# A change to a kernel

A Trainium2 kernel in raw Bass. Each change is traced through the code before it is run; then its result is given, and at the end why.

## The inputs

From the reference program:

~~~python
kernel_name = 'mk_recurrent_d1_jaxref_r4_2a51d3'
~~~

The reference program's inputs, by name, type and shape:

~~~text
L0_attn_x: float32 [8, 512, 512]
L0_attn_Wq: float32 [512, 256]
L0_attn_Wk: float32 [512, 256]
L0_attn_Wkg1: float32 [512, 16]
L0_attn_Wkg2: float32 [16, 256]
L0_attn_bkg2: float32 [256]
L0_attn_Wv: float32 [512, 512]
L0_attn_Wg: float32 [512, 512]
L0_attn_bg: float32 [512]
L0_attn_Wo: float32 [512, 512]
L0_attn_ln1_w: float32 [512]
L0_attn_ln2_w: float32 [512]
L0_attn_W1: float32 [512, 1408]
L0_attn_W3: float32 [512, 1408]
L0_attn_W2: float32 [1408, 512]
L0_ffn_U: float32 [8, 512, 64]
L0_ffn_V: float32 [8, 64, 512]
L0_ffn_W1: float32 [512, 512]
L0_ffn_b1: float32 [512]
L0_ffn_W2: float32 [512, 8]
L0_ffn_b2: float32 [8]
~~~

## The kernel

This version passes the check below. Parts that the changes do not touch are left out, as marked.

~~~python
from contextlib import ExitStack
import concourse.bass as bass
from concourse import mybir
F32 = mybir.dt.float32
F32R = mybir.dt.float32r
ALU = mybir.AluOpType
ACT = mybir.ActivationFunctionType
AX = mybir.AxisListType.X
EXP_LN_SET = "natural_log_exp_and_others"
SILU_SET = "silu_and_others"
# ... lines 11 to 16 stand in the diff
    def add(self, name, per=1, ctx=None):
        assert name not in self.sems
        self.sems[name] = (ctx or self.ctx).enter_context(self.nc.semaphore(f"{self.prefix}_{name}"))
        self.per[name] = per
    def sem(self, name):
        return self.sems[name]
    def at(self, name, i, k=None):
        per = self.per[name]
        return self.sems[name], i * per + (per + (per if k is None else k))
    def at_before(self, name, i, k=None):
        per = self.per[name]
        return self.sems[name], i * per + (per if k is None else k)
    def credits(self, eng):
        for name, sem in self.sems.items():
            eng.sem_inc(sem, self.per[name])
class Regions:
    def __init__(self, counts, name, regions, order, early=()):
        self.counts, self.name, self.regions = counts, name, regions
        self.where, used = {}, [0] * len(regions)
        for n, result in enumerate(order):
# ... lines 37 to 39 left out
        for r, n in enumerate(used):
# ... lines 41 to 52 left out
    def free(self, result, i):
        return self.value("taken", result, i, 1, 0)
# ... lines 55 to 58 left out
    def taken(self, result, i):
        return self.value("taken", result, i, 0, 0)
    def taken_before(self, result, i):
        return self.value("taken", result, i, 0, 1)
def pass_over(pe, ring, results, i):
    for result in results:
        pe.wait_ge(*ring.free(result, i))
        pe.sem_inc(ring.ready_sem(result), 1)
        pe.sem_inc(ring.taken_sem(result), 1)
# ... lines 68 to 71 left out
def product3(pe, out, terms, first=True, last=True):
    end = len(terms) - 1
    for n, ((lh, ll), (rh, rl)) in enumerate(terms):
        pe.matmul(out, lh, rh, start=first and n == 0, stop=False)
        pe.matmul(out, lh, rl, start=False, stop=False)
        ins = pe.matmul(out, ll, rh, start=False, stop=last and n == end)
    return ins
def loop(eng, n, first, body, peel=False):
    loop_parts(eng, n, {None: first}, lambda i, ahead: body(i, lambda: ahead(None)), peel)
def loop_parts(eng, n, parts, body, peel=False, before=None, skip=None, first=True):
    for part, work in parts.items() if first else ():
        if before:
            before(part)
        work(0)
    if before:
        before("body")
    if peel:
        body(0, lambda part: parts[part](1))
    with eng.Fori(1 if peel else 0, n - 1) as i:
        body(i, lambda part: parts[part](i + 1))
    body(n - 1, skip or (lambda part: None))
def nothing(i):
    pass
# ... lines 95 to 129 stand in the diff
    def sb(name, shape, dt=F32):
        return ctx.enter_context(nc.sbuf_tensor("a_" + name, shape, dt))[:]
    w = {name: [sb(name + part, [P, KT, n], F32R) for part in ("hi", "lo")]
         for name, n in (("wkg1", RANK), ("wk", KD), ("wq", KD), ("wv", D), ("wg", D), ("wo", D))}
    w["wkg2"] = sb("wkg2", [P, KD], F32R)
    for name, shape in (("bkg2", [P, KD // P]), ("bg", [P, KT]), ("ln1", [P, KT]),
                        ("stage", [P, 2, D]), ("fold", [P, D // 32, 16]), ("mean", [P, D // 32])):
        w[name] = sb(name, shape)
    return w
def prepare_attention_weights(nc, ctx, pool, w, Wq, Wk, Wkg1, Wkg2, bkg2, Wv, Wg, bg, Wo, ln1_w):
    s_small, s_step = (ctx.enter_context(nc.semaphore(f"aw_{n}")) for n in ("small", "step"))
    s_load = [ctx.enter_context(nc.semaphore(f"aw_load{n}")) for n in range(2)]
    steps = [0]
    def step(ins):
        steps[0] += 1
        ins.then_inc(s_step, 1)
        pool.wait_ge(s_step, steps[0])
    step(pool.memset(w["wkg2"].bitcast(F32), 0.0))
    RANK, KD = Wkg2.shape
    small = w["stage"][0:RANK, 1, 0:KD]
    pool.dma_start(small, Wkg2).then_inc(s_small, 16)
    for dst, src in ((w["bkg2"], bkg2), (w["bg"], bg), (w["ln1"], ln1_w)):
        pool.dma_start(dst, src.rearrange("(m p) -> p m", p=P), allow_slow_non_contiguous=True).then_inc(s_small, 16)
    sources = {"wkg1": Wkg1, "wk": Wk, "wq": Wq, "wv": Wv, "wg": Wg, "wo": Wo}
    jobs = [(name, src, kt) for name, src in sources.items() for kt in range(src.shape[0] // P)]
    def load(n):
        _, src, kt = jobs[n]
        pool.dma_start(w["stage"][:, n % 2, 0:src.shape[1]], src[kt * P:(kt + 1) * P, :]).then_inc(s_load[n % 2], 16)
    load(0)
    pool.wait_ge(s_small, 64)
    for at in (0, 32):
        step(pool.tensor_copy(w["wkg2"][at:at + RANK, :], small))
    step(pool.tensor_tensor(w["wkg2"][64:64 + RANK, :], small, w["wkg2"][0:RANK, :].bitcast(F32), ALU.subtract))
    for n, (name, src, kt) in enumerate(jobs):
        if n + 1 < len(jobs):
            load(n + 1)
        cols = src.shape[1]
        s = w["stage"][:, n % 2, 0:cols]
        pool.wait_ge(s_load[n % 2], 16 * (n // 2 + 1))
        if name == "wv":
            heads = s.rearrange("p (a b) -> p a b", b=32)
            step(pool.tensor_tensor(w["fold"][:, :, 0:16], heads[:, :, 0:16], heads[:, :, 16:32], ALU.add))
            for half in (8, 4, 2, 1):
                step(pool.tensor_tensor(w["fold"][:, :, 0:half], w["fold"][:, :, 0:half],
                                        w["fold"][:, :, half:2 * half], ALU.add))
            step(pool.tensor_scalar(w["mean"], w["fold"][:, :, 0], 1.0 / 32, None, ALU.mult))
            step(pool.tensor_tensor(heads, heads, bcast(w["mean"], 2, 32), ALU.subtract))
        if name != "wo":
            step(pool.tensor_scalar(s, s, w["ln1"][:, kt:kt + 1], None, ALU.mult))
        hi, lo = (part[:, kt, 0:cols] for part in w[name])
        step(pool.tensor_copy(hi, s))
        step(pool.tensor_tensor(lo, s, hi.bitcast(F32), ALU.subtract))
def phase_f(nc, outer, background, consts, shared, x, U, V, W1, b1, W2, b2, xn_d, r1_d, gate_d):
    ident, eps = consts[0], consts[-1]
    NB, T, D = x.shape
    KT, TT = D // P, T // P
    E, R = U.shape[0], U.shape[2]
    ctx = ExitStack()
    with ctx:
        def sb(name, shape, dt=F32):
            return ctx.enter_context(nc.sbuf_tensor("f_" + name, shape, dt))[:]
        w1 = [sb(f"w1{a}", [P, KT, D], F32R) for a in ("hi", "lo")]
        vt = [sb(f"vt{a}", [P, KT, E * R], F32R) for a in ("hi", "lo")]
        ut = [sb(f"ut{a}", [P, KT, D], F32R) for a in ("hi", "lo")]
        w2 = sb("w2", [P, KT, E])
        b1_sb, b2_sb = sb("b1", [P, KT]), sb("b2", [P, E])
        xt = sb("xt", [P, TT, D])
        xn, u_in, gate = shared
        xn_hl = [sb(f"xn{a}", [P, KT, T], F32R) for a in ("hi", "lo")]
        h1 = sb("h1", [P, KT, T])
        assert T == E * R == KT * P == TT * P
        alpha = h1
        vx = alpha_b = gate
        vx_hl = [sb(f"vx{a}", [P, KT, T], F32R) for a in ("hi", "lo")]
        stats, mv = sb("stats", [P, TT, 6]), sb("mv", [P, TT, 2])
        rstd, r1 = sb("rstd", [P, TT]), sb("r1", [P, TT])
        logit, top = sb("logit", [P, TT, E]), sb("top", [P, TT])
        psum = [ctx.enter_context(nc.psum_tensor(f"f_ps{b}", [P, 512], F32))[:] for b in range(8)]
        w1_in, v_in = h1, gate
        turned = [psum[n] for n in (0, 1, 2, 7)]
        s_w1, s_v, s_u, s_small, s_turned, s_whi, s_wlo, s_next = (
            ctx.enter_context(nc.semaphore(f"fw_{n}")) for n in ("w1", "v", "u", "small", "turned", "hi", "lo", "next"))
        w1_pieces = [(w1_in[:, k, :], w1[0][:, k, :], w1[1][:, k, :]) for k in range(KT)]
        vu_pieces = [(turned[m], w[0][:, m, :], w[1][:, m, :]) for w in (vt, ut) for m in range(KT)]
# ... lines 214 to 246 stand in the diff
            def store_r1(i):
                sp.wait_ge(*count.at("r1", i))
                sp.dma_start(row(r1_d, i).rearrange("o (t p) -> p (o t)", p=P), r1,
                                                 allow_slow_non_contiguous=True).then_inc(count.sem("r1_out"), 16)
            def body(i, ahead):
                ahead("x")
                ahead("r1")
                ahead("xn")
            loop_parts(sp, NB, {"x": load, "weights": weights, "r1": store_r1, "xn": store_xn}, body)
            sp.wait_ge(*count.at("xn_out", NB - 1))
            sp.wait_ge(*count.at("r1_out", NB - 1))
            sp.dma_start(u_in, row(xn_d, 0).rearrange("o p m t -> p (o m) t")).then_inc(s_next, 16)
            sp.wait_ge(s_next, 16)
# ... lines 260 to 267 stand in the diff
                for t in range(TT):
                    dve.bn_aggr(mv[:, t, :], stats[:, t, :]).then_inc(count.sem("mv"), 1)
                dve.wait_ge(*count.at("rstd", i))
                dve.wait_ge(*count.at_before("r1_out", i))
                dve.tensor_tensor(r1, mv[:, :, 1], rstd, ALU.mult).then_inc(count.sem("m2"), 1)
                dve.wait_ge(*count.at("m2", i, 1))
                dve.tensor_tensor(r1, r1, rstd, ALU.mult).then_inc(count.sem("m2"), 1)
                for t in range(TT):
                    dve.tensor_scalar(xt[:, t, :], xt[:, t, :], mv[:, t, 0:1], rstd[:, t:t + 1],
                                                    ALU.subtract, ALU.mult).then_inc(count.sem("norm"), 1)
            def split(i):
                dve.wait_ge(*dense.ready_before(f"v{LAST}", i))
                for m in range(KT):
                    dve.wait_ge(*turn.taken(f"xn{m}", i))
                    dve.tensor_copy(xn_hl[0][:, m, :], xn[:, m, :]).then_inc(count.sem("xnhi"), 1)
                    dve.wait_ge(*count.at("xnhi", i, m + 1))
                    dve.tensor_tensor(xn_hl[1][:, m, :], xn[:, m, :],
                                                    xn_hl[0][:, m, :].bitcast(F32), ALU.subtract).then_inc(count.sem("xnlo"), 1)
            def split_weights(pieces, first):
                for n, (src, hi, lo) in enumerate(pieces, first):
                    dve.wait_ge(s_whi, n + 1)
                    dve.tensor_tensor(lo, src, hi.bitcast(F32), ALU.subtract).then_inc(s_wlo, 1)
            def w1_parts(_):
                split_weights(w1_pieces, 0)
            def vu_parts(_):
                split_weights(vu_pieces, KT)
                dve.wait_ge(s_small, 48)
            def body(i, ahead):
                ahead("norm")
                dve.wait_ge(*dense.ready("logit", i))
                lg = dense.region("logit")[:, 0:TT * E].rearrange("p (t e) -> p t e", e=E)
                dve.tensor_tensor(logit, lg, bcast(b2_sb, 1, TT), ALU.add).then_inc(dense.taken_sem("logit"), 1)
                dve.wait_ge(*dense.taken("logit", i))
                dve.tensor_reduce(top, logit, AX, ALU.max).then_inc(count.sem("softmax"), 1)
                dve.wait_ge(*count.at("softmax", i, 1))
                dve.tensor_tensor(logit, logit, bcast(top, 2, E), ALU.subtract).then_inc(count.sem("softmax"), 1)
                dve.wait_ge(*count.at("exp", i))
                dve.tensor_reduce(top, logit, AX, ALU.add).then_inc(count.sem("softmax"), 1)
                dve.wait_ge(*count.at("softmax", i, 3))
                dve.reciprocal(top, top).then_inc(count.sem("softmax"), 1)
                dve.wait_ge(*count.at("softmax", i, 4))
                dve.tensor_tensor(alpha.rearrange("p t (e r) -> p t e r", r=R), bcast(logit, 3, R),
                                                 bcast(bcast(top, 2, E), 3, R), ALU.mult).then_inc(count.sem("alpha"), 1)
                ahead("split")
                dve.wait_ge(*dense.ready_before(f"u{LAST}", i))
                for m in range(KT):
                    dve.wait_ge(*turn.taken(f"alpha{m}", i))
# ... lines 315 to 317 left out
                    dve.wait_ge(*dense.taken(f"v{m}", i))
                    dve.tensor_copy(vx_hl[0][:, m, :], vx[:, m, :]).then_inc(count.sem("vxhi"), 1)
                    dve.wait_ge(*count.at("vxhi", i, m + 1))
                    dve.tensor_tensor(vx_hl[1][:, m, :], vx[:, m, :],
                                                    vx_hl[0][:, m, :].bitcast(F32), ALU.subtract).then_inc(count.sem("vxlo"), 1)
            loop_parts(dve, NB, {"norm": norm, "w1": w1_parts, "split": split, "vu": vu_parts}, body)
        @block.scalar
        def _(act):
            def norm(i):
                act.preload_act_table_set(EXP_LN_SET)
                act.wait_ge(*count.at("mv", i))
                act.activation(rstd, mv[:, :, 1], ACT.Ln, bias=eps).then_inc(count.sem("rstd"), 1)
                act.wait_ge(*count.at("rstd", i, 1))
                act.activation(rstd, rstd, ACT.Exp, scale=-0.5).then_inc(count.sem("rstd"), 1)
                act.wait_ge(*count.at("m2", i))
                act.activation(r1, r1, ACT.Ln, bias=eps).then_inc(count.sem("r1"), 1)
                act.wait_ge(*count.at("r1", i, 1))
                act.activation(r1, r1, ACT.Exp, scale=-0.5).then_inc(count.sem("r1"), 1)
            def fill_xn(i):
                act.wait_ge(*count.at_before("xn_out", i))
                act.wait_ge(*count.at_before("xnlo", i))
# ... lines 339 to 346 stand in the diff
            def w1_parts(_):
# ... lines 348 to 358 stand in the diff
                act.activation(logit, logit, ACT.Exp).then_inc(count.sem("exp"), 1)
                ahead("xn")
                act.preload_act_table_set(SILU_SET)
                act.wait_ge(*count.at_before("gate_out", i))
                for m in range(KT):
                    act.wait_ge(*turn.ready(f"alpha{m}", i))
                    act.activation(alpha_b[:, m, :], turn.region(f"alpha{m}"), ACT.Copy).then_inc(turn.taken_sem(f"alpha{m}"), 1)
                ahead("h")
                for m in range(KT):
                    act.wait_ge(*dense.ready(f"u{m}", i))
# ... lines 369 to 389 stand in the diff
                    pe.wait_ge(*turn.free(f"xn{m}", i))
                    ps = turn.region(f"xn{m}")
                    for t in range(TT):
                        ins = pe.transpose(ps[:, t * P:(t + 1) * P], xt[:, t, m * P:(m + 1) * P], ident)
                    ins.then_inc(turn.ready_sem(f"xn{m}"), 1)
            def linear(i, name, w, src, blocks, split=None):
                for m in blocks:
                    pe.wait_ge(*dense.free(f"{name}{m}", i))
                ps = [dense.region(f"{name}{m}") for m in blocks]
                for k in range(KT):
                    if split:
                        pe.wait_ge(*count.at(split, i, k + 1))
                    for n, m in enumerate(blocks):
                        ins = product3(pe, ps[n], [(tuple(a[:, k, m * P:(m + 1) * P] for a in w),
                                                    tuple(a[:, k, :] for a in src))], first=k == 0, last=k == LAST)
# ... lines 405 to 412 stand in the diff
                pe.wait_ge(*dense.free("logit", i))
                ps = dense.region("logit")
                for m in range(KT):
                    for t in range(2 * m, min(2 * m + 2, TT)):
                        for k in range(KT):
                            ins = pe.matmul(ps[:, t * E:(t + 1) * E], h1[:, k, t * P:(t + 1) * P], w2[:, k, :],
                                            start=k == 0, stop=k == LAST)
                        if t == TT - 1:
                            ins.then_inc(dense.ready_sem("logit"), 1)
                    linear(i, "v", vt, xn_hl, (m,))
                    if m == 1:
                        ahead("xn")
                pe.wait_ge(*count.at("alpha", i))
                for m in range(KT):
                    pe.wait_ge(*turn.free(f"alpha{m}", i))
                    ps = turn.region(f"alpha{m}")
                    for t in range(TT):
                        ins = pe.transpose(ps[:, t * P:(t + 1) * P], alpha[:, t, m * P:(m + 1) * P], ident)
                    ins.then_inc(turn.ready_sem(f"alpha{m}"), 1)
                ahead("h")
# ... lines 433 to 445 stand in the diff
            loop_parts(pe, NB, parts, body, before=before, skip=skip)
        return count.at("gate_out", NB - 1)
def phase_a(nc, outer, consts, gate_stored, shared, w, xn_d, r1_d, xmid_d):
    ident, hmask, causal, avg32, _, ones, eps = consts
    NB, _, KT, T = xn_d.shape
    D = KT * P
    KD = w["wkg2"].shape[1]
    GR = KD // P
    NC = T // P
    KH, VH = 16, 32
    HG = P // KH
    QD = D // P
    HQ = P // VH
    H64, H32 = P // 2, P // 4
    ctx = ExitStack()
    with ctx:
        def sb(name, shape, dt=F32):
            return ctx.enter_context(nc.sbuf_tensor("a_" + name, shape, dt))[:]
        def pair(name, shape):
            return [sb(name + part, shape, F32R) for part in ("hi", "lo")]
# ... lines 466 to 468 left out
        xn, xa, gsilu = shared
# ... lines 470 to 478 left out
        v_tok = sb("v_tok", [P, NC, D])
# ... lines 480 to 487 left out
        psum = [ctx.enter_context(nc.psum_tensor(f"a_ps{b}", [P, 512], F32))[:] for b in range(4)]
        ps_att = [ctx.enter_context(nc.psum_tensor(f"a_att{n}", [P, 2, GR, 2, P], F32))[:] for n in range(2)]
        count = Counts(nc, ctx, "a")
        for name, per in (("xa_in", 32), ("xn_in", 16), ("xa", KT), ("xahi", KT), ("xalo", KT), ("uhi", 2),
# ... lines 492 to 495 left out
                          ("state", GR * (NC - 2)), ("first", NC - 1), ("weighing", NC),
# ... lines 497 to 501 left out
        assert GR == 2 and NC == 4
        order = [(None, ["kt0"]), ("k0", ["k0"]), (None, ["ds0", "kt1"]), ("k1", ["k1"]),
# ... lines 504 to 506 left out
                 (None, outs), ("body", [])]
        early = {part: results for part, results in order if part}
        late = {order[n + 1][0]: results for n, (part, results) in enumerate(order) if not part}
        dense = Regions(count, "dense", psum[0:3], sum((results for _, results in order), []), sum(early.values(), []))
        att = Regions(count, "att", ps_att, [f"{c}_{n}" for c in range(NC) for n in range(2)])
        mix = Regions(count, "mix", psum[3:4], list(range(NC)))
        LAST = KT - 1
        s_next = ctx.enter_context(nc.semaphore("a_next"))
        parity, s_parity = sb("parity", [P, 2]), ctx.enter_context(nc.semaphore("a_parity"))
        block = ctx.enter_context(nc.Block())
# ... lines 517 to 519 left out
        def _(sp):
            count.credits(sp)
            def load_r1(i):
                sp.dma_start(r1, row(r1_d, i).rearrange("o t -> (o t)").partition_broadcast(P)).then_inc(count.sem("xa_in"), 16)
            def load(i):
                sp.wait_ge(*count.at_before("xalo", i))
                sp.dma_start(xa, row(xn_d, i).rearrange("o p m t -> p (o m) t")).then_inc(count.sem("xa_in"), 16)
                load_r1(i)
            def body(i, ahead):
                ahead("xa")
                sp.wait_ge(*count.at_before("xmid_out", i))
                sp.dma_start(xn, row(xn_d, i).rearrange("o p m t -> p (o m) t")).then_inc(count.sem("xn_in"), 16)
            def next_phase(_):
                sp.wait_ge(*count.at("xalo", NB - 1))
                sp.dma_start(xa, row(xmid_d, 0).rearrange("o p m t -> p (o m) t")).then_inc(s_next, 16)
            sp.sem_inc(count.sem("xa_in"), 16)
            load_r1(0)
            loop_parts(sp, NB, {"xa": load}, body, skip=next_phase, first=False)
            sp.wait_ge(s_next, 16)
        @block.vector
        def _(dve):
# ... lines 541 to 552 left out
            def sum_gates(i):
# ... lines 554 to 560 left out
                for g in range(GR):
                    dve.wait_ge(*dense.taken(f"z{g}", i))
# ... lines 563 to 574 left out
            def weigh_upper(i):
                dve.wait_ge(*dense.taken(f"q{GR - 1}", i))
# ... lines 577 to 600 left out
            def clear(_):
                dve.tensor_tensor(parity, hmask[:, 0:2], hmask[:, 2:4], ALU.add).then_inc(s_parity, 1)
                dve.wait_ge(s_parity, 1)
                dve.tensor_tensor(parity, parity, hmask[:, 4:6], ALU.add).then_inc(s_parity, 1)
                dve.wait_ge(s_parity, 2)
                dve.tensor_tensor(parity, parity, hmask[:, 6:8], ALU.add).then_inc(s_parity, 1)
# ... lines 607 to 611 left out
            def body(i, ahead):
                ahead("split")
                for c in range(NC):
# ... lines 615 to 621 left out
                    if c + 1 < NC:
# ... lines 623 to 625 left out
                        for g in range(GR):
                            ins = dve.tensor_tensor(new[:, g, :].rearrange("p (h o v) -> p h o v", o=2, v=VH),
                                                    bcast(ds[:, g], 1, HG // 2),
                                                    bcast(hmask.rearrange("p (h o) -> p h o", o=2), 3, VH), ALU.mult)
                            if g == 0:
                                ins.then_inc(count.sem("first"), 1)
                        ins.then_inc(dense.taken_sem(f"ds{c}"), 1)
                        if c > 0:
                            dve.wait_ge(*count.at("first", i, c + 1))
                            dve.wait_ge(*dense.taken(f"ds{c}", i))
# ... lines 636 to 656 left out
            def gated(i, c):
                dve.wait_ge(*count.at("rn", i, c + 1))
                dve.tensor_tensor(rn, rn, oc, ALU.mult).then_inc(count.sem("og"), 1)
                dve.wait_ge(*dense.taken(f"g{LAST}", i))
# ... lines 661 to 670 left out
        def _(pool):
            def scale(i):
                pool.wait_ge(*count.at("xa_in", i))
                for m in range(KT):
                    pool.tensor_tensor(xa[:, m, :], xa[:, m, :], r1, ALU.mult).then_inc(count.sem("xa"), 1)
            def body(i, ahead):
                ahead("scale")
            loop_parts(pool, NB, {"scale": scale}, body)
        @block.scalar
        def _(act):
            def half(buf, n, part):
                return flat(buf).rearrange("p (b a t) -> p b a t", a=2, t=n // 2)[:, :, part, :]
            def split(i):
                act.wait_ge(*dense.ready_before(f"g{LAST}", i))
                for m in range(KT):
                    act.wait_ge(*count.at("xa", i, m + 1))
                    act.activation(xa_hl[0][:, m, :], xa[:, m, :], ACT.Copy).then_inc(count.sem("xahi"), 1)
            def fill(name, buf, g, scale):
                def part(i):
                    act.wait_ge(*dense.ready(f"{name}{g}", i))
                    act.activation(flat(buf[:, g * NC:(g + 1) * NC, :]),
                                                            dense.region(f"{name}{g}"), ACT.Copy, scale=scale).then_inc(dense.taken_sem(f"{name}{g}"), 1)
# ... lines 693 to 705 left out
            def value(i, c):
                act.wait_ge(*dense.ready(f"v{c}", i))
                act.activation(v_tok[:, c, :], dense.region(f"v{c}"), ACT.Copy).then_inc(dense.taken_sem(f"v{c}"), 1)
            def exponentials(i):
# ... lines 710 to 722 left out
                act.activation(last, cum[:, :, P - 1], ACT.Copy, scale=GATE_SCALE).then_inc(count.sem("bias"), 1)
                act.wait_ge(*count.at("bias", i))
                for gc in range(GR * NC):
                    ins = act.activation(khat[:, gc, :], cum[:, gc, :], ACT.Exp, scale=-GATE_SCALE,
                                         bias=last[:, gc:gc + 1])
                ins.then_inc(count.sem("ekh"), 1)
# ... lines 729 to 740 left out
            def body(i, ahead):
                ahead("split")
                for c in range(NC):
                    if c + 1 < NC:
                        act.wait_ge(*dense.ready(f"kt{c}", i))
                        act.activation(flat(kt_sb), dense.region(f"kt{c}")[:, 0:GR * P],
                                                            ACT.Copy).then_inc(dense.taken_sem(f"kt{c}"), 1)
# ... lines 748 to 756 left out
                    act.activation(flat(oc), ps, ACT.Copy).then_inc(mix.taken_sem(c), 1)
# ... lines 758 to 762 left out
                act.wait_ge(*dense.taken(f"o{LAST}", i))
                act.dma_start(row(xmid_d, i).rearrange("o p m t -> p (o m) t"), xn).then_inc(count.sem("xmid_out"), 16)
            def inverse_deviation(i, c):
# ... lines 766 to 769 left out
                act.activation(flat(rn), ps, ACT.Ln, bias=eps).then_inc(dense.taken_sem(f"var{c}"), 1)
                act.wait_ge(*dense.taken(f"var{c}", i))
                act.activation(rn, rn, ACT.Exp, scale=-0.5).then_inc(count.sem("rn"), 1)
            parts = {"split": split}
# ... lines 774 to 780 left out
        def _(pe):
            def linear(i, name, w, src, m):
                pe.wait_ge(*dense.free(f"{name}{m}", i))
                ps = dense.region(f"{name}{m}")
                product3(pe, ps, [
                    (tuple(a[:, k, m * P:(m + 1) * P] for a in w), tuple(a[:, k, :] for a in src)) for k in range(KT)]).then_inc(dense.ready_sem(f"{name}{m}"), 1)
            def weights(i, c):
# ... lines 788 to 800 left out
                for g in range(GR):
                    gc = g * NC + c
                    q64, q32, qd = qx64[:, gc], qx32[:, 2 * gc:2 * gc + 2], qxd[:, 4 * gc:4 * gc + 4]
                    for s, at, keys, q in ((0, H64, lv64, q64), (H32, H64, lv64, q64), (H64, H64 + H32, lv32, q32[:, 1]),
# ... lines 805 to 807 left out
                        for strip in range(4):
                            ins = block_product(strip, g, s, at, keys, q)
                            if g == GR - 1 and (s, at) == (0, 0) and strip == 1:
                                ins.then_inc(att.ready_sem(f"{c}_0"), 1)
                ins.then_inc(att.ready_sem(f"{c}_1"), 1)
            def variance(i, c):
# ... lines 814 to 816 left out
                pe.matmul(ps, avg32, flat(sq), start=True, stop=True).then_inc(dense.ready_sem(f"var{c}"), 1)
            def keys(i):
                pe.wait_ge(*dense.free("k0", i))
                ps = dense.region("k0")
                for k in range(KT):
                    pe.wait_ge(*count.at("xalo", i, k + 1))
                    ins = product3(pe, ps, [(tuple(a[:, k, 0:P] for a in wk), tuple(a[:, k, :] for a in xa_hl))],
                                   first=k == 0, last=k == LAST)
                ins.then_inc(dense.ready_sem("k0"), 1)
# ... lines 826 to 830 left out
            def key_gates(i):
                pe.wait_ge(*dense.taken("u", i))
# ... lines 833 to 845 left out
            def body(i, ahead):
                weights(i, 0)
                for c in range(NC):
                    gcs = [g * NC + c for g in range(GR)]
                    if c + 1 < NC:
# ... lines 851 to 853 left out
                        for g in range(GR):
                            ins = pe.transpose(ps[:, g * P:(g + 1) * P], khat[:, gcs[g], :], ident)
                        ins.then_inc(dense.ready_sem(f"kt{c}"), 1)
# ... lines 857 to 859 left out
                        pe.wait_ge(*dense.taken(f"kt{c}", i))
                        pe.wait_ge(*dense.free(f"ds{c}", i))
                        ps = dense.region(f"ds{c}")
                        for g in range(GR):
                            for strip in range(4):
                                n, at = 2 * VH, H32 * strip
                                h = g * HG + 2 * strip
                                ins = pe.matmul(ps[at:at + H32, g * n:(g + 1) * n], kt_sb[:, g, at:at + H32],
                                                v_tok[:, c, h * VH:h * VH + n], start=True, stop=True,
                                                tile_position=(0, at))
                        ins.then_inc(dense.ready_sem(f"ds{c}"), 1)
# ... lines 871 to 876 left out
                    for n in range(2):
                        pe.wait_ge(*att.taken(f"{c}_{n}", i))
                    if c > 0:
                        pe.wait_ge(*count.at("mqh", i))
                    if c == 1:
                        pe.wait_ge(*dense.taken("ds0", i))
# ... lines 883 to 889 left out
                    for h in range(QD * HQ):
                        quad, j = h // HQ, h % HQ
                        strip, odd = h % HG // 2, h % 2
                        ins = pe.matmul(ps[VH * j:VH * (j + 1), quad, :], v_tok[:, c, VH * h:VH * (h + 1)],
                                        a_sb[strip // 2][:, strip % 2, h // HG, odd, :], start=c == 0, stop=True,
                                        tile_position=(0, VH * j), skip_group_check=c > 0)
                    ins.then_inc(mix.ready_sem(c), 1)
# ... lines 897 to 904 left out
            parts = {"k0": keys, "k1": lambda i: linear(i, "k", wk, xa_hl, 1),
# ... lines 906 to 911 left out
def phase_m(nc, consts, xmid_stored, shared, x, xmid_d, gate_d, W1, W3, W2, ln2_w, out):
    ident, avg_all, eps = consts[0], consts[4], consts[-1]
    NB, _, KT, T = xmid_d.shape
    D, F = W1.shape
    FT = F // P
    TT = T // P
    AHEAD = 2
    STAGES = 4
    ctx = ExitStack()
    with ctx:
        def sb(name, shape, dt=F32):
            return ctx.enter_context(nc.sbuf_tensor("m_" + name, shape, dt))[:]
        def pair(name, shape):
            return [sb(name + part, shape, F32R) for part in ("hi", "lo")]
        w1, w3 = pair("w1", [P, KT, F]), pair("w3", [P, KT, F])
# ... lines 927 to 929 left out
        xt = sb("xt", [P, TT, D])
# ... lines 931 to 936 left out
        psum = [ctx.enter_context(nc.psum_tensor(f"m_ps{b}", [P, 512], F32))[:] for b in range(8)]
        count = Counts(nc, ctx, "m")
# ... lines 939 to 945 left out
        turned = [f"t{t}" for t in range(TT)]
        dense = Regions(count, "dense", psum[1:4], late + early, early)
# ... lines 948 to 955 left out
        s_ln2 = ctx.enter_context(nc.semaphore("m_ln2"))
        s_load = [ctx.enter_context(nc.semaphore(f"m_wload{n}")) for n in range(STAGES)]
        s_scaled, s_whi, s_wlo = (ctx.enter_context(nc.semaphore(f"m_w{n}")) for n in ("scaled", "hi", "lo"))
        block = ctx.enter_context(nc.Block())
# ... lines 960 to 962 left out
        def _(sp):
            count.credits(sp)
            sp.dma_start(ln2, ln2_w.rearrange("(m p) -> p m", p=P), allow_slow_non_contiguous=True).then_inc(s_ln2, 16)
            def load(i):
                sp.wait_ge(*count.at_before("xslo", i))
                sp.dma_start(xm, row(xmid_d, i).rearrange("o p m t -> p (o m) t")).then_inc(count.sem("xm_in"), 16)
            def weights(first, end):
                for n in range(first, end):
                    src = jobs[n][0]
                    if n >= STAGES:
                        sp.wait_ge(s_wlo, n - STAGES + 1)
                    sp.dma_start(stage[n % STAGES], src).then_inc(s_load[n % STAGES], 16)
            def body(i, ahead):
                ahead("xm")
                if isinstance(i, int) and i == 0:
                    weights(STAGES, len(jobs))
                    sp.wait_ge(*xmid_stored)
                sp.wait_ge(s_wlo, len(jobs))
                sp.wait_ge(*count.at_before("y", i))
                sp.dma_start(xres, row(xmid_d, i).rearrange("o p m t -> p (o m) t")).then_inc(count.sem("xres_in"), 16)
                sp.wait_ge(*acc.ready_before(f"t{TT - 1}", i))
                sp.dma_start(gate, row(gate_d, i).rearrange("o p m t -> p (o m) t")).then_inc(count.sem("gate_in"), 16)
                sp.wait_ge(*count.at_before("out_out", i))
                sp.dma_start(xt, row(x, i).rearrange("o (tt p) d -> p (o tt) d", p=P)).then_inc(count.sem("x_in"), 16)
                sp.wait_ge(*acc.taken(f"t{TT - 1}", i))
                sp.dma_start(row(out, i).rearrange("o (tt p) d -> p (o tt) d", p=P), xt).then_inc(count.sem("out_out"), 16)
            weights(0, STAGES)
            sp.sem_inc(count.sem("xm_in"), 16)
            loop_parts(sp, NB, {"xm": load}, body, peel=True, first=False)
            sp.wait_ge(*count.at("out_out", NB - 1))
        @block.vector
        def _(dve):
            def weights(j):
                if j >= FT:
                    return
                for n in range(3 * j, 3 * j + 3):
                    _, scale, hi, lo = jobs[n]
# ... lines 1000 to 1003 left out
                for n in range(3 * j, 3 * j + 3):
                    _, scale, hi, lo = jobs[n]
# ... lines 1006 to 1020 left out
            def hidden(i, j):
# ... lines 1022 to 1027 left out
            def body(i, ahead):
                first = isinstance(i, int) and i == 0
# ... lines 1030 to 1057 left out
            parts = {"weights0": first_weights, "scale": scale, "split": split, "weights": second_weights,
# ... lines 1059 to 1061 left out
        def _(act):
            def weights(j):
                if j >= FT:
                    return
                for n in range(3 * j, 3 * j + 3):
                    _, scale, hi, _ = jobs[n]
# ... lines 1068 to 1105 left out
            def body(i, ahead):
                first = isinstance(i, int) and i == 0
# ... lines 1108 to 1122 left out
            parts = {"squares": squares, "weights0": first_weights, "rms": rms, "weights": second_weights,
# ... lines 1124 to 1126 left out
        def _(pool):
            def add_squares(i, ahead):
                pool.wait_ge(*count.at_before("xs", i))
                pool.wait_ge(*count.at("sq", i, 2))
                pool.tensor_tensor(sq_sum, sq[0], sq[1], ALU.add).then_inc(count.sem("sqsum"), 1)
                for m in range(2, KT):
                    pool.wait_ge(*count.at("sqsum", i, m - 1))
                    pool.wait_ge(*count.at("sq", i, m + 1))
                    pool.tensor_tensor(sq_sum, sq_sum, sq[m % 2], ALU.add).then_inc(count.sem("sqsum"), 1)
            loop(pool, NB, nothing, add_squares)
        @block.tensor
        def _(pe):
# ... lines 1139 to 1143 left out
            def up(i, j, parts=(0, 1)):
                for n in parts:
# ... lines 1146 to 1149 left out
                    for k in range(KT):
# ... lines 1151 to 1156 left out
                        ins = pe.matmul(ps, wl, xh, start=False, stop=k == KT - 1)
                    ins.then_inc(dense.ready_sem(f"{ab}{j}"), 1)
            def down(i, j):
# ... lines 1160 to 1162 left out
                for m in range(KT):
# ... lines 1164 to 1170 left out
                    ins = pe.matmul(ps, ll, rh, start=False, stop=j == FT - 1)
# ... lines 1172 to 1175 left out
            def turn(i, t):
                pe.wait_ge(*acc.free(f"t{t}", i))
                ps = acc.region(f"t{t}")
                for m in range(KT):
                    pe.wait_ge(*count.at("y", i, m + 1))
                    ins = pe.transpose(ps[:, m * P:(m + 1) * P], gate[:, m, t * P:(t + 1) * P], ident)
                ins.then_inc(acc.ready_sem(f"t{t}"), 1)
            def body(i, ahead):
# ... lines 1184 to 1203 left out
            parts = {"ms": mean_square, "up0": lambda i: up(i, 0), "up1a": lambda i: up(i, 1, (0,)),
# ... lines 1205 to 1210 left out
def build(nc, x, Wq, Wk, Wkg1, Wkg2, bkg2, Wv, Wg, bg, Wo, ln1_w, ln2_w, W1, W3, W2, U, V, fW1, fb1, fW2, fb2, out):
    NB, T, D = x.shape
    KT = D // P
# ... lines 1214 to 1217 left out
    with ExitStack() as ctx:
        consts = [ctx.enter_context(nc.sbuf_tensor(n, s, F32))[:] for n, s in (
# ... lines 1220 to 1222 left out
        shared = [ctx.enter_context(nc.sbuf_tensor(n, [P, KT, T], F32))[:] for n in ("row0", "row1", "row2")]
# ... lines 1224 to 1245 left out
~~~

## The check

Each version is built for the chip and then run in the instruction-level simulator with its race detector on. The run must end, and the outputs must be finite and agree with the reference within bounds. A version can fail by a data race, a semaphore race, a deadlock, NaN or inf, wrong values, a read of memory that it has not written, or a refusal by the build. The simulator fills memory that was never written with NaN and refuses most reads of bytes that still belong to an earlier tile. The race detector takes semaphore waits and drains, with what follows from them, as order. Queue order serves between TensorE's matmuls and transposes, except in the row-tile case below; on another engine it does not order a compute instruction's write after an earlier compute instruction's read, whatever the distance. It also counts as data races, when nothing orders them, two engines on one PSUM bank and 32-partition quadrant, reads included; two matmuls from different row tiles of one tiling mode into one bank and quadrant; and two Pool instructions in which different Q7 cores both read or both write the same 16 partitions, the cores being counted from each operand's start partition. A wait on an engine's compute instruction covers its earlier compute instructions. Most reads of SBUF or PSUM bytes last written under another tensor's name are refused, padding included.

## Change 1, to the kernel above

~~~diff
--- before.py
+++ after.py
@@ -11,6 +11,7 @@
 P = 128
 EPS = 1e-5
 GATE_SCALE = 1.0 / 16.0
+FIRST_CONSTANTS = 3
 class Counts:
     def __init__(self, nc, ctx, prefix):
         self.nc, self.ctx, self.prefix, self.sems, self.per = nc, ctx, prefix, {}, {}
@@ -95,35 +96,33 @@
 def row(dram, i):
     return dram[bass.ds(i, 1)]
 def make_constants(nc, consts, D):
-    with ExitStack() as ctx:
-        s_fill = ctx.enter_context(nc.semaphore("s_fill"))
-        block = ctx.enter_context(nc.Block())
-        ident, hmask, causal, avg32, avg_all, ones, eps = consts
-        @block.gpsimd
-        def _(pool):
-            n = 0
-            def step(ins):
-                nonlocal n
-                n += 1
-                ins.then_inc(s_fill, 1)
-                pool.wait_ge(s_fill, n)
-            def select(ap, op, base, pattern, cm, fill):
-                step(pool.affine_select(out=ap, in_=ap, compare_op=op, fill=fill, base=base,
-                                        pattern=pattern, channel_multiplier=cm))
-            step(pool.memset(ident, 0.0))
-            select(ident, ALU.not_equal, 0, [[-1, P]], 1, 1.0)
-            step(pool.memset(hmask, 1.0))
-            select(hmask, ALU.is_ge, 0, [[-16, 8]], 1, 0.0)
-            select(hmask, ALU.is_ge, 15, [[16, 8]], -1, 0.0)
-            step(pool.memset(causal, 1.0))
-            select(causal, ALU.is_ge, 0, [[1, P]], -1, 0.0)
-            step(pool.memset(avg32, 1.0 / 32))
-            a = avg32.rearrange("p (a b) -> p a b", b=32)
-            select(a, ALU.is_ge, 0, [[-32, 4], [0, 32]], 1, 0.0)
-            select(a, ALU.is_ge, 31, [[32, 4], [0, 32]], -1, 0.0)
-            step(pool.memset(avg_all, 1.0 / D))
-            step(pool.memset(eps, EPS))
-            step(pool.memset(ones, 1.0))
+    pass
+def fill_constants(pool, consts, D, s_fill):
+    ident, hmask, causal, avg32, avg_all, ones, eps = consts
+    n = 0
+    def step(ins):
+        nonlocal n
+        n += 1
+        ins.then_inc(s_fill, 1)
+        pool.wait_ge(s_fill, n)
+    def select(ap, op, base, pattern, cm, fill):
+        step(pool.affine_select(out=ap, in_=ap, compare_op=op, fill=fill, base=base,
+                                pattern=pattern, channel_multiplier=cm))
+    step(pool.memset(ident, 0.0))
+    select(ident, ALU.not_equal, 0, [[-1, P]], 1, 1.0)
+    step(pool.memset(eps, EPS))
+    assert n == FIRST_CONSTANTS
+    step(pool.memset(hmask, 1.0))
+    select(hmask, ALU.is_ge, 0, [[-16, 8]], 1, 0.0)
+    select(hmask, ALU.is_ge, 15, [[16, 8]], -1, 0.0)
+    step(pool.memset(causal, 1.0))
+    select(causal, ALU.is_ge, 0, [[1, P]], -1, 0.0)
+    step(pool.memset(avg32, 1.0 / 32))
+    a = avg32.rearrange("p (a b) -> p a b", b=32)
+    select(a, ALU.is_ge, 0, [[-32, 4], [0, 32]], 1, 0.0)
+    select(a, ALU.is_ge, 31, [[32, 4], [0, 32]], -1, 0.0)
+    step(pool.memset(avg_all, 1.0 / D))
+    step(pool.memset(ones, 1.0))
 def flat(ap):
     return ap.rearrange("p a b -> p (a b)")
 def attention_weights(nc, ctx, KT, D, KD, RANK):
@@ -214,33 +213,37 @@
         count = Counts(nc, ctx, "f")
         for name, per in (("stats", TT), ("mv", TT), ("rstd", 2), ("m2", 2), ("r1", 2), ("norm", TT),
                           ("xnhi", KT), ("xnlo", KT), ("softmax", 4), ("exp", 1), ("alpha", 1), ("vxhi", KT),
-                          ("vxlo", KT), ("x_in", 16), ("xn_out", 16), ("r1_out", 16)):
+                          ("vxlo", KT), ("xn_out", 16), ("r1_out", 16),
+                          *((f"x_in{t}", 16) for t in range(TT))):
             count.add(name, per)
         count.add("gate_out", 16, outer)
         xn_parts, alphas, hs, vs, us = ([f"{n}{m}" for m in range(KT)] for n in ("xn", "alpha", "h", "v", "u"))
         turn = Regions(count, "turn", psum[0:3], xn_parts + alphas, xn_parts)
         dense = Regions(count, "dense", psum[3:8], ["logit"] + vs + hs + us, hs)
         LAST = KT - 1
+        s_fill = ctx.enter_context(nc.semaphore("f_fill"))
         block = ctx.enter_context(nc.Block())
         @block.gpsimd
         def _(pool):
+            fill_constants(pool, consts, D, s_fill)
             background(ctx, pool)
         @block.sync
         def _(sp):
             count.credits(sp)
             def load(i):
                 sp.wait_ge(*turn.ready_before(f"xn{LAST}", i))
-                sp.dma_start(xt, row(x, i).rearrange("o (tt p) d -> p (o tt) d", p=P)).then_inc(count.sem("x_in"), 16)
+                for t in range(TT):
+                    sp.dma_start(xt[:, t, :], row(x, i)[:, t * P:(t + 1) * P, :].rearrange("o p d -> p (o d)")).then_inc(count.sem(f"x_in{t}"), 16)
             def weights(_):
                 sp.dma_start(w1_in, W1.rearrange("(k p) n -> p k n", p=P)).then_inc(s_w1, 16)
+                sp.dma_start(v_in, V.rearrange("(m a) r d -> (a r) m d", a=P // R)).then_inc(s_v, 16)
                 sp.dma_start(b1_sb, b1.rearrange("(kt p) -> p kt", p=P),
                              allow_slow_non_contiguous=True).then_inc(s_small, 16)
                 sp.dma_start(w2, W2.rearrange("(kt p) e -> p kt e", p=P)).then_inc(s_small, 16)
-                sp.dma_start(b2_sb, b2.partition_broadcast(P)).then_inc(s_small, 16)
-                sp.dma_start(v_in, V.rearrange("(m a) r d -> (a r) m d", a=P // R)).then_inc(s_v, 16)
                 for m in range(KT):
                     sp.dma_start(u_in[:, m, :].rearrange("p (k r) -> p k r", r=R),
                                  U[:, m * P:(m + 1) * P, :].rearrange("k p r -> p k r")).then_inc(s_u, 16)
+                sp.dma_start(b2_sb, b2.partition_broadcast(P)).then_inc(s_small, 16)
             def store_xn(i):
                 sp.wait_ge(*turn.taken(f"xn{LAST}", i))
                 sp.dma_start(row(xn_d, i).rearrange("o p m t -> p (o m) t"), xn).then_inc(count.sem("xn_out"), 16)
@@ -260,8 +263,8 @@
         @block.vector
         def _(dve):
             def norm(i):
-                dve.wait_ge(*count.at("x_in", i))
                 for t in range(TT):
+                    dve.wait_ge(*count.at(f"x_in{t}", i))
                     dve.bn_stats(stats[:, t, :], xt[:, t, :]).then_inc(count.sem("stats"), 1)
                 dve.wait_ge(*count.at("stats", i))
                 dve.memset(top, 0.0)
@@ -339,8 +342,16 @@
                 for m in range(KT):
                     act.wait_ge(*turn.ready(f"xn{m}", i))
                     act.activation(xn[:, m, :], turn.region(f"xn{m}"), ACT.Copy).then_inc(turn.taken_sem(f"xn{m}"), 1)
+            def split_turned(n):
+                act.wait_ge(s_turned, n + 1)
+                src, hi, lo = vu_pieces[n]
+                act.activation(hi, src, ACT.Copy).then_inc(s_whi, 1)
             def hidden(i):
-                for m in range(KT):
+                first = isinstance(i, int) and i == 0
+                for m in range(KT):
+                    if first and m in (1, KT - 1):
+                        for n in range(KT if m > 1 else 0, 2 * KT if m > 1 else KT):
+                            split_turned(n)
                     act.wait_ge(*dense.ready(f"h{m}", i))
                     act.activation(h1[:, m, :], dense.region(f"h{m}"), ACT.Relu,
                                                        bias=b1_sb[:, m:m + 1]).then_inc(dense.taken_sem(f"h{m}"), 1)
@@ -348,11 +359,7 @@
                 act.wait_ge(s_w1, 16)
                 for src, hi, lo in w1_pieces:
                     act.activation(hi, src, ACT.Copy).then_inc(s_whi, 1)
-                act.wait_ge(s_small, 48)
-            def vu_parts(_):
-                for n, (src, hi, lo) in enumerate(vu_pieces):
-                    act.wait_ge(s_turned, n + 1)
-                    act.activation(hi, src, ACT.Copy).then_inc(s_whi, 1)
+                act.wait_ge(s_small, 16)
             def body(i, ahead):
                 ahead("norm")
                 act.wait_ge(*count.at("softmax", i, 2))
@@ -369,21 +376,19 @@
                     act.activation(gate[:, m, :], dense.region(f"u{m}"), ACT.Silu).then_inc(dense.taken_sem(f"u{m}"), 1)
                 act.wait_ge(*dense.taken(f"u{LAST}", i))
                 act.dma_start(row(gate_d, i).rearrange("o p m t -> p (o m) t"), gate).then_inc(count.sem("gate_out"), 16)
-            loop_parts(act, NB, {"norm": norm, "w1": w1_parts, "xn": fill_xn, "h": hidden, "vu": vu_parts},
-                       body)
+            act.wait_ge(s_fill, FIRST_CONSTANTS)
+            loop_parts(act, NB, {"norm": norm, "w1": w1_parts, "xn": fill_xn, "h": hidden}, body)
         @block.tensor
         def _(pe):
-            def turn_weights(_):
-                pe.wait_ge(*turn.taken(f"xn{LAST}", 0))
-                for w, (s_in, need, src) in enumerate(((s_v, 16, v_in), (s_u, 16 * KT, u_in))):
-                    pe.wait_ge(s_in, need)
-                    for m in range(KT):
-                        if w > 0:
-                            pe.wait_ge(s_wlo, KT + m + 1)
-                        for k in range(KT):
-                            ins = pe.transpose(turned[m][:, k * P:(k + 1) * P], src[:, k, m * P:(m + 1) * P], ident)
-                        ins.then_inc(s_turned, 1)
-                pe.wait_ge(s_wlo, KT + len(vu_pieces))
+            def turn_weights(w):
+                s_in, need, src = ((s_v, 16, v_in), (s_u, 16 * KT, u_in))[w]
+                pe.wait_ge(s_in, need)
+                for m in range(KT):
+                    if w > 0:
+                        pe.wait_ge(s_wlo, KT + m + 1)
+                    for k in range(KT):
+                        ins = pe.transpose(turned[m][:, k * P:(k + 1) * P], src[:, k, m * P:(m + 1) * P], ident)
+                    ins.then_inc(s_turned, 1)
             def turn_row(i):
                 pe.wait_ge(*count.at("norm", i))
                 for m in range(KT):
@@ -405,8 +410,16 @@
                         if k == LAST:
                             ins.then_inc(dense.ready_sem(f"{name}{m}"), 1)
             def hidden(i):
+                first = isinstance(i, int) and i == 0
                 linear(i, "h", w1, xn_hl, (0,), "xnlo")
                 for m in range(1, KT):
+                    if first and m == 1:
+                        pe.wait_ge(*turn.taken(f"xn{LAST}", 0))
+                        turn_weights(0)
+                    if first and m == LAST:
+                        turn_weights(1)
+                        pass_over(pe, dense, us, -1)
+                        pass_over(pe, turn, alphas, -1)
                     linear(i, "h", w1, xn_hl, (m,))
             def body(i, ahead):
                 pe.wait_ge(*dense.taken(f"h{LAST}", i))
@@ -433,13 +446,16 @@
                 linear(i, "u", ut, vx_hl, (0,), "vxlo")
                 for m in range(1, KT):
                     linear(i, "u", ut, vx_hl, (m,))
-            parts = {"xn": turn_row, "h": hidden, "vu": turn_weights}
+            parts = {"xn": turn_row, "h": hidden}
             def before(part):
+                if part == "xn":
+                    pass_over(pe, dense, ["logit"] + vs, -1)
+                    pe.wait_ge(s_fill, FIRST_CONSTANTS)
                 if part == "h":
                     pe.wait_ge(s_wlo, KT)
-                    pass_over(pe, turn, alphas, -1)
-                if part in ("h", "body"):
-                    pass_over(pe, dense, {"h": ["logit"] + vs, "body": us}[part], -1)
+                if part == "body":
+                    pe.wait_ge(s_wlo, KT + len(vu_pieces))
+                    pe.wait_ge(s_small, 48)
             def skip(part):
                 slots, results = {"xn": (turn, xn_parts), "h": (dense, hs)}[part]
                 pass_over(pe, slots, results, NB)
~~~

### Trace

1. The hunks in order.
 - `FIRST_CONSTANTS = 3`: a semaphore threshold.
 - `make_constants`: emptied. Its fills move to `fill_constants`, with `eps` placed third, on `f_fill`.
 - `phase_f` counts: `x_in` becomes one `x_in{t}` per token tile. `f_fill` is added, and Pool fills before `background`.
 - SP: `xt` loads in TT pieces. `v_in` moves before `b1`, and `b2` moves after the U loads. `s_small` still counts `b1`, `w2`, `b2`.
 - DVE `norm`: one wait per tile.
 - ACT: the V and U splits move inside `hidden(0)`. The wait on `s_small` drops from 48 to 16. A wait on `s_fill` is added.
 - PE: `turn_weights(w)` is called inside `hidden(0)`, on banks 0, 1, 2, 7. The `pass_over` calls move.
 - PE `before`: waits on `s_fill`, on `s_wlo` at KT + 2·KT, and on `s_small` at 48.

2. Constants. Are `ident` and `eps` complete at `s_fill >= 3`? The steps are memset ident (1), select ident (2), memset eps (3). Each is followed by `pool.wait_ge(s_fill, n)`, so no later increment can fill in for an earlier one. ACT waits before its first `bias=eps`, and PE waits before its first transpose with `ident`. The printed DVE code of `phase_f` reads no constant. The masks belong to `phase_a`, behind the end of this block; the `build` lines that join the phases are left out. Nothing printed breaks here.

3. The x pieces. `row(x, i)[:, t * P:(t + 1) * P, :]` rearranged to `p (o d)` is [128, D], matching `xt[:, t, :]`. Each piece has its own semaphore. Its credit of 16 comes from `count.credits(sp)` and the DMA adds 16, so `at(.., 0)` is 32. The next load waits for `xn{LAST}` to be ready, and PE reached that through `norm`, which comes after every `x_in{t}` wait. So no two loads on one `x_in{t}` are outstanding together. This closes.

4. The dense ring. KT = 4 follows from `KT = D // P` with D = 512; `psum[n] for n in (0, 1, 2, 7)`, which is indexed by m, has as many entries. If the regions go round robin over banks 3 to 7, then logit is 3, v0..v3 are 4..7, h0..h3 are 3..6, u0 is 7 and u1..u3 are 3..5; the allocation lines are left out. At start-up PE passes logit and v at -1, runs h0, h1, h2, and passes u at -1 before h3. Could `free("u3", -1)` wait on something after h3? On this layout it needs h2 taken. ACT takes h2 at m=2, before its m=3 work, so the wait is met. h3 on bank 6 does not follow any u. Order within each ring slot is kept.

5. The turn ring. `alphas` at -1 are passed after `turn_weights(1)`, and still after the xn results. `turn_weights(0)` follows `pe.wait_ge(*turn.taken(f"xn{LAST}", 0))`. ACT takes xn0..xn3 in order, and a wait on an engine's compute instruction covers its earlier compute instructions, so banks 0 to 2 are drained. Bank 7 has had no data yet. The first `alpha` transpose comes after the wait for `s_wlo` 12 in `before("body")`, so the weight pieces are drained by then.

6. Weight transposes, by hand. ACT takes h0, then at m=1 waits for `s_turned` 1..4. PE issues those four after h0 and before h1, so there is no cycle. ACT raises `s_whi` from 4 to 8, and DVE in `vu_parts` waits for 5..8 and raises `s_wlo` to 8. At w=1, m=0 PE waits for `s_wlo` 5, which is DVE's finish with bank 0. At m=3 it waits for 8, the finish with bank 7. ACT reaches the second four at m=3, after taking h2, and PE issues them before h3. ACT reading bank n+1 while DVE reads bank n uses different banks. When bank 0 comes round again, ACT reads it only after PE rewrote it, which came after DVE's piece.

7. Aliases. `w1_in` is `h1`. Could ACT's `Relu` into `h1[:, 0, :]` overtake the w1 split? PE waits for `s_wlo >= KT` before "h", and ACT waits for `dense.ready("h0")`, so DVE's four reads are done. `v_in` is `gate`. It is read by `turn_weights(0)` and rewritten by `alpha_b` only in the body, after the transposes. `u_in` is separate from `xn` and `gate`. These close.

8. The small loads. ACT needs only `b1_sb` for `bias=b1_sb[:, m:m + 1]`, and now waits with `act.wait_ge(s_small, 16)`. SP issues `b1` with `.then_inc(s_small, 16)`, then `w2` with `.then_inc(s_small, 16)`, and after the U loads `b2` with the same. No wait stands between `b1` and `w2`. Does the value 16 identify `b1`? The Trainium skill page "DMA: Bandwidth & Descriptors" says completion is not first-in first-out per issuing engine. It also says that two DMAs in flight sharing one semaphore can pass a threshold with the later one's partial completions. The `w2` DMA can supply some of the 16 while bytes of `b1_sb` are still missing. `b1` is a strided 4-byte pattern and `w2` has runs of E elements.

9. Is there another order that saves it? ACT's other waits before the first `Relu` are `s_w1` and `dense.ready("h0")`. PE reached h0 through `s_fill`, `norm`, `s_wlo >= KT` and `xnlo`. None of these descends from the completion of `b1`. PE's and DVE's waits for 48 are the full total and are sound, but they come after the first `Relu` or on other engines. In the old code ACT also waited for 48, the sum of all three loads, so no ambiguity existed. The `s_u` wait of `16 * KT` is likewise the full total.

10. Remaining waits. `s_wlo` at 12 and `s_whi` at n+1 each have a single in-order producing engine. `s_fill` has one producer. Only the 16 on `s_small` can be met by different increments.

11. Weighing. Ring order, PSUM banks, aliases and start-up waits hold as far as printed, and no deadlock follows. The partial wait on `s_small` can be met by either of two unordered DMAs on every build of this code. That is a property of the program, whatever the simulated timing. The unordered read of `b1_sb` is its consequence, so a data-race report is the second possibility. The forecast is a semaphore race at ACT's `act.wait_ge(s_small, 16)`.

Verdict before the run: it fails with a semaphore race (chance of passing: 7 in 100).

### Result

The version failed with a semaphore race.

~~~text
SemaphoreRace: Activation (I-714) waits for semaphore $103 fw_small >= 16, which can be met by SP (I-378) (incremented it to 16) and also by SP (I-384) (incremented it to 48): on hardware the wait may pass after either.
~~~

## Trying a fix

Steps 8 and 10 found it: Activation's wait on `fw_small` for 16 wants `b1`, likely I-378, but I-384, likely `b2` and named with the count 48, can supply it too. `b1` needs its own semaphore; the `w2` and `b2` total becomes 32 for DVE and PE.

~~~diff
--- before.py
+++ after.py
@@ -207,6 +207,6 @@
         w1_in, v_in = h1, gate
         turned = [psum[n] for n in (0, 1, 2, 7)]
-        s_w1, s_v, s_u, s_small, s_turned, s_whi, s_wlo, s_next = (
-            ctx.enter_context(nc.semaphore(f"fw_{n}")) for n in ("w1", "v", "u", "small", "turned", "hi", "lo", "next"))
+        s_w1, s_v, s_u, s_b1, s_small, s_turned, s_whi, s_wlo, s_next = (
+            ctx.enter_context(nc.semaphore(f"fw_{n}")) for n in ("w1", "v", "u", "b1", "small", "turned", "hi", "lo", "next"))
         w1_pieces = [(w1_in[:, k, :], w1[0][:, k, :], w1[1][:, k, :]) for k in range(KT)]
         vu_pieces = [(turned[m], w[0][:, m, :], w[1][:, m, :]) for w in (vt, ut) for m in range(KT)]
@@ -239,5 +239,5 @@
                 sp.dma_start(v_in, V.rearrange("(m a) r d -> (a r) m d", a=P // R)).then_inc(s_v, 16)
                 sp.dma_start(b1_sb, b1.rearrange("(kt p) -> p kt", p=P),
-                             allow_slow_non_contiguous=True).then_inc(s_small, 16)
+                             allow_slow_non_contiguous=True).then_inc(s_b1, 16)
                 sp.dma_start(w2, W2.rearrange("(kt p) e -> p kt e", p=P)).then_inc(s_small, 16)
                 for m in range(KT):
@@ -295,5 +295,5 @@
             def vu_parts(_):
                 split_weights(vu_pieces, KT)
-                dve.wait_ge(s_small, 48)
+                dve.wait_ge(s_small, 32)
             def body(i, ahead):
                 ahead("norm")
@@ -360,5 +360,5 @@
                 for src, hi, lo in w1_pieces:
                     act.activation(hi, src, ACT.Copy).then_inc(s_whi, 1)
-                act.wait_ge(s_small, 16)
+                act.wait_ge(s_b1, 16)
             def body(i, ahead):
                 ahead("norm")
@@ -456,5 +456,5 @@
                 if part == "body":
                     pe.wait_ge(s_wlo, KT + len(vu_pieces))
-                    pe.wait_ge(s_small, 48)
+                    pe.wait_ge(s_small, 32)
             def skip(part):
                 slots, results = {"xn": (turn, xn_parts), "h": (dense, hs)}[part]
~~~

Only the `b1` load raises `s_b1`, so 16 there means that `b1_sb` has landed before the first `Relu`. The 32 on `s_small` is the full total of `w2` and `b2`, which PE and DVE need. A stale 48 would hang; both printed waits are changed. One more semaphore is a small cost. The main risk is a second fault in the moved ring and bank work that this report hid. Chance of passing: 88 in 100.

The patched version passed the check.

The pass confirms that a separate `s_b1`, with the `s_small` totals recounted to 32, removes the reported race; the patched version was not run on a chip. It cures the fault and adds no order beyond what is needed: ACT still starts its first `Relu` without waiting for `w2` or `b2_sb`. It costs one semaphore. No run tested the change's other hunks alone, so none is proven separately.

## Why change 1 failed

A wait for a count must not be reachable through increments of transfers that it does not mean, unless they are ordered after the wait or after the increments that it counted. The check and its message apply that rule; the DMA page gives the hardware reason. Before the change `act.wait_ge(s_small, 48)`, the full total, protected the bias read.

By that page a chip could be harmed: ACT could apply an incomplete bias and compute wrong hidden values (not run).

The trace in hindsight. The forecast was right, and for the right cause. Step 8 decided it by asking whether 16 identifies `b1`; step 9 found no other order.

Step 9 is false where it says that ACT's other waits before the first `Relu` are `s_w1` and `dense.ready("h0")`. The wait on `s_fill` and the waits in `norm` and `fill_xn` come before it too. None of them depends on `b1`, so the step's conclusion stands.

Step 11 counts one load too few in "can be met by either of two unordered DMAs". Three loads increment `s_small`, and the message shows the increment to 48. Step 8 had listed `b2` but blamed only `w2`.

Step 4 rested on left-out allocation lines, and step 2 left the joining lines in `build` open. The patched version keeps those arrangements and passes, so the check finds no fault in them; that holds for the simulator only.

No run reported the data race that step 11 gave as the second possibility.

To carry over. When a wait on a shared semaphore asks for less than the full total, check whether increments that it does not mean can supply that count. If they can, and they are ordered neither after the wait nor after the increments that it counts, add such an order, or give the awaited work its own semaphore and recount the remaining totals.
